# A change to a kernel

A Trainium2 kernel in Tile for eight cores. Each change is traced through the code before it is run; then its result is given, and at the end why.

## The inputs

From the reference program:

~~~python
kernel_name = 'mk_adj_resnorm_d2_adj_512_8be6e3'
def setup_float32(seed: int = 0):
    np.random.seed(seed)
    _w = jnp.asarray
    def _rec_inputs():
        import jax
        import jax.numpy as jnp
        _gk = jax.random.key(0)
        x = -0.001547 + 1.001 * jax.random.normal(jax.random.fold_in(_gk, 1), (128, 128, 512), jnp.float32)
        _w = (1.0 + jnp.arange(128, dtype=jnp.float32)) ** -0.5
        _w = _w / _w.mean()
        _pij = jnp.clip(0.125 * _w[:, None] * _w[None, :], 0.0, 1.0)
        _a = jax.random.uniform(jax.random.fold_in(_gk, 2), (128, 128)) < _pij
        _a = jnp.logical_or(_a, jnp.swapaxes(_a, -1, -2))
        _a = jnp.logical_or(_a, jnp.eye(128, dtype=bool))
        _af = _a.astype(jnp.float32)
        _af = _af * jax.random.uniform(jax.random.fold_in(_gk, 3), (128, 128), jnp.float32, 0.05, 0.237401)
        adj = _af
        return x, adj
    x, adj = _rec_inputs()
    def _L0_gnn_setup():
        import jax, jax.numpy as jnp
        import numpy as np
        key = jax.random.key(0)
        k1, k2, k3, k4 = jax.random.split(key, 4)
        B, D, N = (4, 128, 512)
        scale = 1.0 / np.sqrt(2 * D)
        x = jax.random.normal(k1, (B, D, N), dtype=jnp.float32)
        W1 = jax.random.normal(k2, (D, D), dtype=jnp.float32) * scale
        W2 = jax.random.normal(k3, (D, D), dtype=jnp.float32) * scale
        b = jax.random.normal(k4, (D,), dtype=jnp.float32) * scale
        return {'x': x, 'W1': W1, 'W2': W2, 'b': b}
    _L0_gnn_all = _L0_gnn_setup()
    _L0_gnn_in = {k: v for k, v in _L0_gnn_all.items() if k in ('b', )}
    del _L0_gnn_all
    def _L1_gnn_setup():
        import jax, jax.numpy as jnp
        import numpy as np
        B, N, D, H = (16, 1025, 512, 8)
        LN_EPS = 1e-05
        def _make_mask(key, n):
            n_proto = n - 1
            adj = jax.random.bernoulli(key, 0.03, (n_proto, n_proto)).astype(jnp.float32)
            adj = jnp.clip(adj + adj.T + jnp.eye(n_proto, dtype=jnp.float32), 0.0, 1.0)
            mask = jnp.zeros((n, n), dtype=jnp.float32)
            mask = mask.at[0, :].set(1.0).at[:, 0].set(1.0)
            mask = mask.at[1:, 1:].set(adj)
            return mask
        key = jax.random.key(0)
        ks = jax.random.split(key, 7)
        s = 1.0 / np.sqrt(D)
        return {'x': jax.random.normal(ks[0], (B, N, D), dtype=jnp.float32), 'w_qkv': jax.random.uniform(ks[1], (D, 3 * D), dtype=jnp.float32, minval=-s, maxval=s), 'w_proj': jax.random.uniform(ks[2], (D, D), dtype=jnp.float32, minval=-s, maxval=s), 'b_proj': jnp.zeros((D,), dtype=jnp.float32), 'ln_gamma': jnp.ones((D,), dtype=jnp.float32), 'ln_beta': jnp.zeros((D,), dtype=jnp.float32), 'attn_mask': _make_mask(ks[3], N)}
    _L1_gnn_all = _L1_gnn_setup()
    _L1_gnn_in = {k: v for k, v in _L1_gnn_all.items() if k in ('w_qkv', 'w_proj', 'b_proj', 'ln_gamma', 'ln_beta', )}
    del _L1_gnn_all
    return {
        "x": x,
        "adj": adj,
        "L0_gnn_b": _L0_gnn_in["b"],
        "L1_gnn_w_qkv": _L1_gnn_in["w_qkv"],
        "L1_gnn_w_proj": _L1_gnn_in["w_proj"],
        "L1_gnn_b_proj": _L1_gnn_in["b_proj"],
        "L1_gnn_ln_gamma": _L1_gnn_in["ln_gamma"],
        "L1_gnn_ln_beta": _L1_gnn_in["ln_beta"],
    }
def setup_inputs():
    return {k: jnp.asarray(v).astype(jnp.bfloat16) for k, v in setup_float32(0).items()}
~~~

## The kernel

This version passes the check below.

~~~python
import concourse.bass as bass
import concourse.tile as tile
from concourse import mybir
from concourse.libnrt import PhysicalAddress, fabric_of
from concourse.masks import make_identity
N_CORES = 8
NODE = 128
BPC = 16
NP = BPC // 2
CHUNKS = [2] * 4 + [1] * 8
T = 128
D = 512
H = 8
HD = 64
EPS = 1e-5
NEG = -1e30
GRAM_MAX = (74 / 64) ** 4
WV_MAX = 512.0
BF = mybir.dt.bfloat16
F32 = mybir.dt.float32
ACTF = mybir.ActivationFunctionType
ALU = mybir.AluOpType
AX = mybir.AxisListType
ENG = mybir.EngineType
def input_shard_spec():
    return {"x": (("core_a", "core_b", "hbm"), None, None)}
def kernel(tc, ins, outs):
    nc = tc.nc
    x = ins["x"]
    adj = ins["adj"]
    w_qkv = ins["L1_gnn_w_qkv"]
    w_proj = ins["L1_gnn_w_proj"]
    b_proj = ins["L1_gnn_b_proj"]
    gamma = ins["L1_gnn_ln_gamma"]
    beta = ins["L1_gnn_ln_beta"]
    out = outs[0]
    out_v = out.rearrange("(r b) n d -> n r b d", r=N_CORES)
    x_v = x.rearrange("b n d -> n b d")
    fabric = fabric_of("TRN2")
    phys_of = {PhysicalAddress.from_phys(k).to_logical(): k for k in range(NODE)}
    from contextlib import ExitStack
    with ExitStack() as es:
        pool = lambda name, bufs, **kw: es.enter_context(tc.tile_pool(name=name, bufs=bufs, **kw))
        const = pool("const", 1)
        keep = pool("keep", 1)
        work = pool("work", 2)
        small = pool("small", 4)
        PS = bass.MemoryType.PSUM
        ps_t = pool("ps_t", 1, space=PS)
        ps_mm = pool("ps_mm", 3, space=PS)
        ps_s = pool("ps_s", 2, space=PS)
        ps_o = pool("ps_o", 1, space=PS)
        land = const.tile([128, N_CORES - 1, BPC, D], BF, name="land")
        nc.scalar.preload_act_table_set("natural_log_exp_and_others")
        wqkv = const.tile([128, 4, 3 * D], BF, name="wqkv")
        wv_ = w_qkv.rearrange("(k p) f -> p k f", p=128)
        adj_t = const.tile([128, 128], BF, name="adj_t")
        wp = const.tile([128, 4, D], BF, name="wp")
        bp_bc = const.tile([128, D], BF, name="bp_bc")
        g_bc = const.tile([128, D], BF, name="g_bc")
        be_bc = const.tile([128, D], BF, name="be_bc")
        xs = [keep.tile([128, 2, D], BF, name=f"x{p}") for p in range(NP)]
        def load_x(p):
            nc.sync.dma_start(out=xs[p][:], in_=x_v[:, 2 * p:2 * p + 2, :])
        def load_w(c):
            fs = slice(c * D, (c + 1) * D)
            nc.sync.dma_start(out=wqkv[:, :, fs], in_=wv_[:, :, fs])
        load_x(0)
        nc.scalar.dma_start(out=adj_t[:], in_=adj[:, :])
        load_w(0)
        load_w(1)
        load_w(2)
        load_x(1)
        nc.sync.dma_start(out=be_bc[:], in_=beta[None, :].to_broadcast([128, D]))
        load_x(2)
        nc.sync.dma_start(out=wp[:], in_=w_proj.rearrange("(k p) f -> p k f", p=128))
        load_x(3)
        for t, src in ((bp_bc, b_proj), (g_bc, gamma)):
            nc.sync.dma_start(out=t[:], in_=src[None, :].to_broadcast([128, D]))
        for p in range(4, NP):
            load_x(p)
        ident = const.tile([128, 128], BF, name="ident")
        make_identity(nc, ident[:])
        mneg = const.tile([128, 4, 128], BF, name="mneg")
        m01 = const.tile([128, 4, 128], BF, name="m01")
        def mask_transpose():
            tpa = ps_mm.tile([128, 4, 128], BF, name="mm")
            nc.tensor.transpose(tpa[:, 0, :], adj_t[:], ident[:])
            return tpa
        def make_m01(tpa):
            for j in range(4):
                nc.vector.tensor_scalar(out=m01[:, j, :], in0=tpa[:, 0, :], scalar1=0.0, scalar2=None,
                                        op0=ALU.not_equal)
        def make_mneg():
            for j in range(4):
                nc.vector.tensor_scalar(out=mneg[:, j, :], in0=adj_t[:], scalar1=0.0, scalar2=NEG,
                                        op0=ALU.is_equal, op1=ALU.mult)
        def warm_up(n):
            ps = ps_s.tile([128, 4, 128], F32, name="s")
            for i in range(n):
                nc.tensor.matmul(ps[:, i % 4, :], lhsT=ident[:], rhs=ident[:], start=True, stop=True)
        eps_t = const.tile([128, 1], F32, name="eps_t")
        nc.vector.memset(eps_t[:], EPS)
        ones = const.tile([1, 128], BF, name="ones")
        nc.vector.memset(ones[:], 1.0)
        def mean_var(src, mv):
            st = small.tile([128, 6], F32, name="st")
            nc.vector.bn_stats(out=st[:], in_=src)
            nc.vector.bn_aggr(out=mv, in_=st[:])
        def rstd(var, k, tag, scale=1.0):
            rs = small.tile([128, k], F32, name=f"rs_{tag}")
            nc.scalar.activation(out=rs[:], in_=var, func=ACTF.Ln, bias=eps_t[:], scale=scale)
            nc.scalar.activation(out=rs[:], in_=rs[:], func=ACTF.Exp, scale=-0.5)
            return rs
        def stats(src, tag):
            mv = small.tile([128, 2], F32, name=f"mv_{tag}")
            mean_var(src, mv[:])
            return mv, rstd(mv[:, 1:2], 1, tag)
        x1s, xTs, qks, vs = {}, {}, {}, {}
        st1 = {}
        def ln1_stats(p):
            mv = small.tile([128, 2, 2], F32, name="mv_1")
            for u in range(2):
                mean_var(xs[p][:, u, :], mv[:, u, :])
            st1[p] = mv
        def ln1_rstd(p):
            st1[p] = st1[p], rstd(st1[p][:, :, 1], 2, "1")
        def ln1_norm(p):
            mv, rs = st1[p]
            for u in range(2):
                x1 = work.tile([128, D], BF, name="x1", bufs=8)
                nc.vector.tensor_scalar(out=x1[:], in0=xs[p][:, u, :], scalar1=mv[:, u, 0:1],
                                        scalar2=rs[:, u:u + 1], op0=ALU.subtract, op1=ALU.mult)
                x1s[2 * p + u] = x1
        def add_beta(b):
            nc.gpsimd.tensor_tensor(out=xs[b // 2][:, b % 2, :], in0=x1s[b][:], in1=be_bc[:], op=ALU.add)
        psum = {}
        def x_transpose(b, early=False):
            tp = (ps_mm if early else ps_t).tile([128, 4, 128], BF, name="mm" if early else "tp")
            for k in range(4):
                nc.tensor.transpose(tp[:, k, :], x1s[b][:, k * 128:(k + 1) * 128], ident[:])
            psum["xT", b] = tp
        def x_copy(b):
            xT = work.tile([128, 4, T], BF, name="xT", bufs=5)
            nc.vector.tensor_copy(xT[:], psum.pop(("xT", b))[:])
            xTs[b] = xT
        def qk_mm(b, c):
            ps = ps_mm.tile([128, 4, T], F32, name="mm")
            for j in range(4):
                m = 4 * c + j
                for k in range(4):
                    nc.tensor.matmul(ps[:, j, :], lhsT=wqkv[:, k, m * 128:(m + 1) * 128],
                                     rhs=xTs[b][:, k, :], start=(k == 0), stop=(k == 3))
            psum["qk", b, c] = ps
        def qk_copy(b, c, copy=nc.scalar.copy):
            if c == 0:
                qks[b] = work.tile([128, 8, T], BF, name="qk", bufs=5)
            copy(out=qks[b][:, 4 * c:4 * c + 4, :], in_=psum.pop(("qk", b, c))[:])
        def v_mm(b):
            ps = ps_mm.tile([128, D], F32, name="mm")
            for k in range(4):
                nc.tensor.matmul(ps[:], lhsT=xTs[b][:, k, :],
                                 rhs=wqkv[:, k, 2 * D:3 * D], start=(k == 0), stop=(k == 3))
            psum["v", b] = ps
        def v_copy(b):
            v = work.tile([128, H, HD + 1], BF, name="v", bufs=4)
            nc.gpsimd.memset(v[:, :, HD:HD + 1], 1.0)
            nc.scalar.copy(out=v[:, :, 0:HD], in_=psum.pop(("v", b))[:].rearrange("p (h d) -> p h d", h=H))
            vs[b] = v
        ets, obs, oTs = {}, {}, {}
        def scores(b, pe_mask=False):
            qk = qks[b]
            ss = [ps_s.tile([128, 4, 128], F32, name="s") for _ in range(2)]
            if pe_mask:
                for par in range(2):
                    nc.tensor.matmul(ss[par][:], lhsT=ident[:], rhs=mneg[:], start=True, stop=False)
            for j in range(4):
                for par in range(2):
                    lo = par * HD
                    nc.tensor.matmul(ss[par][:, j, :], lhsT=qk[lo:lo + HD, 4 + j, :],
                                     rhs=qk[lo:lo + HD, j, :], start=not pe_mask,
                                     stop=not pe_mask or j == 3)
            psum["s", b] = ss
            ets[b] = [None, None]
        def exp(b, par):
            if ("s", b) in psum:
                e = work.tile([128, 4, 128], BF, name="e", bufs=4)
                nc.scalar.activation(out=e[:], in_=psum["s", b][par][:], func=ACTF.Exp, scale=HD ** -0.5)
                ets[b][par] = e
        def mask(b, par):
            if ("s", b) in psum:
                e = ets[b][par]
                nc.gpsimd.tensor_tensor(out=e[:], in0=e[:], in1=m01[:], op=ALU.mult)
        def scores_safe(b, pe_mask=False):
            qk = qks[b]
            ets[b] = []
            for par in range(2):
                lo = par * HD
                sc = ps_s.tile([128, 4, 128], F32, name="s")
                nc.tensor.matmul(sc[:], lhsT=ident[:], rhs=mneg[:], start=True, stop=False)
                for j in range(4):
                    nc.tensor.matmul(sc[:, j, :], lhsT=qk[lo:lo + HD, j, :],
                                     rhs=qk[lo:lo + HD, 4 + j, :], start=False, stop=(j == 3))
                nmx = small.tile([128, 4], F32, name="nmx")
                nc.vector.tensor_reduce(out=nmx[:], in_=sc[:], axis=AX.X, op=ALU.max)
                nc.vector.tensor_scalar(out=nmx[:], in0=nmx[:], scalar1=-(HD ** -0.5), scalar2=None,
                                        op0=ALU.mult)
                e = work.tile([128, 4, 128], BF, name="e", bufs=4)
                for j in range(4):
                    nc.scalar.activation(out=e[:, j, :], in_=sc[:, j, :], func=ACTF.Exp,
                                         bias=nmx[:, j:j + 1], scale=HD ** -0.5)
                tp = ps_t.tile([128, 4, 128], BF, name="tp")
                for j in range(4):
                    nc.tensor.transpose(tp[:, j, :], e[:, j, :], ident[:])
                nc.vector.tensor_copy(e[:], tp[:])
                ets[b].append(e)
        def attn_v(b):
            o = ps_o.tile([128, 2, 512], F32, name="o")
            ov = o[:, :, 0:4 * (HD + 1)].rearrange("p a (j d) -> p a j d", d=HD + 1)
            for par in range(2):
                for j in range(4):
                    nc.tensor.matmul(ov[:, par, j, :], lhsT=ets[b][par][:, j, :], rhs=vs[b][:, 2 * j + par, :],
                                     start=True, stop=True)
            psum["o", b] = ov
        def o_norm(b):
            ov = psum.pop(("o", b))
            ob = work.tile([128, 4, 2, HD], BF, name="ob")
            rc = small.tile([128, 2, 4], F32, name="rc")
            nc.vector.reciprocal(out=rc[:], in_=ov[:, :, :, HD])
            nc.vector.tensor_tensor(out=ob[:].rearrange("p j a d -> p a j d"), in0=ov[:, :, :, 0:HD],
                                    in1=rc[:].unsqueeze(3).to_broadcast([128, 2, 4, HD]), op=ALU.mult)
            obs[b] = ob
        def o_transpose(b):
            tp = ps_t.tile([128, 4, 128], BF, name="tp")
            for k in range(4):
                nc.tensor.transpose(tp[:, k, :], obs[b][:, k, :, :].rearrange("p a d -> p (a d)"), ident[:])
            psum["oT", b] = tp
        def o_copy(b):
            oT = work.tile([128, 4, 128], BF, name="oT")
            nc.scalar.copy(out=oT[:], in_=psum.pop(("oT", b))[:])
            oTs[b] = oT
        def center_proj():
            mu = small.tile([128, 5], F32, name="mu")
            nc.vector.tensor_reduce(out=mu[:, 0:4], in_=wp[:], axis=AX.X, op=ALU.add)
            nc.vector.tensor_reduce(out=mu[:, 4:5], in_=bp_bc[:], axis=AX.X, op=ALU.add)
            nc.vector.tensor_scalar(out=mu[:], in0=mu[:], scalar1=1.0 / D, scalar2=None, op0=ALU.mult)
            for k in range(4):
                nc.vector.tensor_scalar(out=wp[:, k, :], in0=wp[:, k, :], scalar1=mu[:, k:k + 1], scalar2=None,
                                        op0=ALU.subtract)
            nc.vector.tensor_scalar(out=bp_bc[:], in0=bp_bc[:], scalar1=mu[:, 4:5], scalar2=None,
                                    op0=ALU.subtract)
        st = {}
        def proj_mm(b, fused=False):
            ps = ps_mm.tile([128, D], F32, name="mm")
            if fused:
                nc.tensor.matmul(ps[:], lhsT=ones[:], rhs=bp_bc[0:1, :], start=True, stop=False)
            for k in range(4):
                nc.tensor.matmul(ps[:], lhsT=oTs[b][:, k, :], rhs=wp[:, k, :], start=(k == 0 and not fused),
                                 stop=(k == 3))
            psum["p", b] = ps
        def o1_add(b):
            o1 = work.tile([128, D], BF, name="o1")
            nc.vector.tensor_tensor(out=o1[:], in0=psum.pop(("p", b))[:], in1=bp_bc[:], op=ALU.add)
            st["o1", b] = o1
        def o1_of(b):
            return st["o1", b] if ("o1", b) in st else psum["p", b]
        def o1_square(b):
            n = work.tile([128, D], BF, name="n")
            sq = small.tile([128, 1], F32, name="sq")
            nc.scalar.activation(out=n[:], in_=o1_of(b)[:], func=ACTF.Square, accum_out=sq[:])
            st["n", b], st["sq", b] = n, sq
        def s1_add(b):
            eng = nc.gpsimd if ("o1", b) in st else nc.vector
            s1 = work.tile([128, D], BF, name="s1")
            eng.tensor_tensor(out=s1[:], in0=o1_of(b)[:], in1=xs[b // 2][:, b % 2, :], op=ALU.add)
            st["s1", b] = s1
        def rstd2(b):
            st["r2", b] = rstd(st["sq", b][:], 1, "2", scale=1.0 / D)
        def n_scale(b):
            n, rs = st["n", b], st["r2", b]
            if ("o1", b) in st:
                nc.vector.tensor_scalar(out=n[:], in0=o1_of(b)[:], scalar1=rs[:], scalar2=None, op0=ALU.mult)
            else:
                nc.scalar.activation(out=n[:], in_=o1_of(b)[:], func=ACTF.Copy, scale=rs[:])
        def n_gamma(b):
            n = st["n", b]
            nc.vector.tensor_tensor(out=n[:], in0=n[:], in1=g_bc[:], op=ALU.mult)
        def y_stats(b):
            n = st["n", b]
            nc.vector.tensor_tensor(out=n[:], in0=n[:], in1=st["s1", b][:], op=ALU.add)
            mv = small.tile([128, 2], F32, name="mv_3")
            mean_var(n[:], mv[:])
            st["mv", b] = mv
        def rstd3(b):
            st["r3", b] = rstd(st["mv", b][:, 1:2], 1, "3")
        def out_norm(b):
            nc.vector.tensor_scalar(out=xs[b // 2][:, b % 2, :], in0=st["n", b][:], scalar1=st["mv", b][:, 0:1],
                                    scalar2=st["r3", b][:], op0=ALU.subtract, op1=ALU.mult)
        def gather(c, b0, nb, ot):
            cs = slice(b0, b0 + nb)
            for arm in tc.SwitchCoreId([ENG.Pool, ENG.SP], n=NODE):
                r = arm.logical % N_CORES
                base = arm.logical - r
                dst = PhysicalAddress.from_phys(phys_of[base])
                m = lambda pa: fabric.reachable_engines(pa.rid, pa.se_id, dst.rid, dst.se_id)
                if r:
                    cc.remote_dma(land[:, r - 1, cs, :], ot, remote_sem=cc.sems[c],
                                  pid=dst.pnc, routing_id=dst.rid, dma_engine_mask=m(arm.pa))
                else:
                    if c == 0:
                        cc.wait_entry_barrier(synchronizes=[land[:]])
                    total = sum(m(PhysicalAddress.from_phys(phys_of[base + q])).bit_count()
                                for q in range(1, N_CORES))
                    cc.wait_inc(cc.sems[c], total, acquire=[land[:, :, cs, :]])
                    for b in range(b0, b0 + nb):
                        nc.sync.dma_start(out=out_v[:, 1:, b, :], in_=land[:, :, b, :])
                    nc.sync.dma_start(out=out_v[:, 0, cs, :], in_=ot)
        gram = [const.tile([128, 4, 128], BF, name=f"gram{c}") for c in range(2)]
        halves = const.tile([128, 3], F32, name="halves")
        wv_sq = const.tile([128, 4], F32, name="wv_sq")
        def gram_of(c):
            ps = ps_s.tile([128, 4, 128], F32, name="s")
            for j in range(4):
                for k in range(4):
                    w = wqkv[:, k, c * D + j * 128:c * D + (j + 1) * 128]
                    nc.tensor.matmul(ps[:, j, :], lhsT=w, rhs=w, start=(k == 0), stop=(k == 3))
            for lo in (0, HD):
                nc.vector.tensor_copy(gram[c][lo:lo + HD, :, lo:lo + HD], ps[lo:lo + HD, :, lo:lo + HD])
        def guard_init():
            for c in range(2):
                nc.gpsimd.memset(gram[c][:], 0.0)
            nc.gpsimd.memset(halves[:], 0.0)
            nc.gpsimd.memset(halves[0:HD, 0:1], 1.0)
            nc.gpsimd.memset(halves[HD:128, 1:2], 1.0)
            nc.gpsimd.memset(halves[:, 2:3], GRAM_MAX / WV_MAX)
        def wv_squares():
            for k in range(4):
                junk = work.tile([128, D], BF, name="n")
                nc.scalar.activation(out=junk[:], in_=wqkv[:, k, 2 * D:3 * D], func=ACTF.Square,
                                     accum_out=wv_sq[:, k:k + 1])
        def guard_flag():
            ps = ps_s.tile([128, 4, 128], F32, name="s")
            for j in range(4):
                nc.tensor.matmul(ps[:, j, :], lhsT=gram[0][:, j, :], rhs=gram[1][:, j, :], start=True, stop=True)
            sq = work.tile([128, 4, 128], BF, name="e", bufs=4)
            nc.scalar.activation(out=sq[:], in_=ps[:], func=ACTF.Square)
            return sq
        def guard_end(sq):
            part = small.tile([128, 4], F32, name="part")
            nc.vector.tensor_reduce(out=part[:], in_=sq[:], axis=AX.X, op=ALU.add)
            return part
        def guard_last(part):
            ps = ps_s.tile([128, 512], F32, name="s")
            for c in range(2):
                nc.tensor.matmul(ps[0:1, 4 * c:4 * c + 4], lhsT=halves[:, c:c + 1], rhs=part[:], start=True, stop=True)
            for k in range(4):
                nc.tensor.matmul(ps[0:1, 8:9], lhsT=halves[:, 2:3], rhs=wv_sq[:, k:k + 1], start=(k == 0), stop=(k == 3))
            worst = small.tile([1, 1], F32, name="worst")
            nc.vector.tensor_reduce(out=worst[:], in_=ps[0:1, 0:9], axis=AX.X, op=ALU.max)
            flag = const.tile([1, 1], mybir.dt.int32, name="flag")
            nc.vector.tensor_scalar(out=flag[:], in0=worst[:], scalar1=GRAM_MAX, scalar2=None,
                                    op0=ALU.is_le)
            return flag
        chunk_of = [(c, i, n) for c, n in enumerate(CHUNKS) for i in range(n)]
        def send(b):
            c, i, n = chunk_of[b]
            if i == n - 1:
                b0 = b - n + 1
                gather(c, b0, n, xs[b // 2][:, b0 % 2:b0 % 2 + n, :])
        def pipeline(scores_of):
            for t in range(BPC - 2):
                lag = t - 2
                scores_of(t)
                if t >= 1:
                    o_norm(t - 1)
                if lag >= 1:
                    send(lag - 1)
                exp(t, 0)
                if lag >= 0:
                    o1_add(lag)
                mask(t, 0)
                qk_mm(t + 2, 0)
                if lag >= 0:
                    o1_square(lag)
                if t + 4 < BPC:
                    if t % 2 == 0:
                        ln1_stats(t // 2 + 2)
                if t % 2 == 1 and t + 3 < BPC:
                    ln1_norm(t // 2 + 2)
                exp(t, 1)
                if t >= 1:
                    o_transpose(t - 1)
                if lag >= 0:
                    s1_add(lag)
                mask(t, 1)
                if lag >= 0:
                    rstd2(lag)
                qk_copy(t + 2, 0)
                if t >= 1:
                    o_copy(t - 1)
                qk_mm(t + 2, 1)
                if lag >= 0:
                    n_scale(lag)
                    n_gamma(lag)
                if t + 3 < BPC:
                    x_transpose(t + 3)
                    x_copy(t + 3)
                if lag >= 0:
                    y_stats(lag)
                qk_copy(t + 2, 1)
                v_mm(t + 1)
                if t % 2 == 0 and t + 4 < BPC:
                    ln1_rstd(t // 2 + 2)
                if t >= 1:
                    proj_mm(t - 1)
                if lag >= 0:
                    rstd3(lag)
                v_copy(t + 1)
                if lag >= 0:
                    out_norm(lag)
                add_beta(t + 2)
                attn_v(t)
                if t == 0:
                    center_proj()
            b = BPC - 2
            scores_of(b, True)
            o_norm(b - 1)
            send(b - 3)
            exp(b, 0)
            o1_add(b - 2)
            o1_square(b - 2)
            exp(b, 1)
            o_transpose(b - 1)
            s1_add(b - 2)
            rstd2(b - 2)
            o_copy(b - 1)
            scores_of(b + 1, True)
            n_scale(b - 2)
            n_gamma(b - 2)
            v_mm(b + 1)
            exp(b + 1, 0)
            y_stats(b - 2)
            exp(b + 1, 1)
            attn_v(b)
            o_norm(b)
            proj_mm(b - 1)
            v_copy(b + 1)
            rstd3(b - 2)
            o_transpose(b)
            out_norm(b - 2)
            send(b - 2)
            o_copy(b)
            o1_add(b - 1)
            attn_v(b + 1)
            o1_square(b - 1)
            s1_add(b - 1)
            o_norm(b + 1)
            proj_mm(b, True)
            rstd2(b - 1)
            o_transpose(b + 1)
            o_copy(b + 1)
            n_scale(b - 1)
            n_gamma(b - 1)
            o1_square(b)
            s1_add(b)
            proj_mm(b + 1, True)
            y_stats(b - 1)
            rstd2(b)
            n_scale(b)
            rstd3(b - 1)
            n_gamma(b)
            out_norm(b - 1)
            send(b - 1)
            y_stats(b)
            o1_square(b + 1)
            s1_add(b + 1)
            rstd2(b + 1)
            n_scale(b + 1)
            rstd3(b)
            n_gamma(b + 1)
            out_norm(b)
            send(b)
            y_stats(b + 1)
            rstd3(b + 1)
            out_norm(b + 1)
            send(b + 1)
        def arm(scores_of):
            nonlocal cc
            with tc.collective(replica_groups=[list(range(N_CORES))], shared_outs=[land[:]],
                               sems=len(CHUNKS)) as cc:
                with tc.manual_schedule(engines={ENG.PE, ENG.DVE, ENG.Activation, ENG.Pool}):
                    pipeline(scores_of)
        cc = None
        guard_init()
        with tc.manual_schedule(engines={ENG.PE, ENG.DVE, ENG.Activation}):
            warm_up(28)
            ln1_stats(0)
            ln1_rstd(0)
            ln1_norm(0)
            tpa = mask_transpose()
            x_transpose(0, True)
            x_copy(0)
            gram_of(0)
            make_m01(tpa)
            x_transpose(1, True)
            x_copy(1)
            qk_mm(0, 0)
            qk_copy(0, 0)
            wv_squares()
            gram_of(1)
            qk_mm(0, 1)
            qk_copy(0, 1)
            sq = guard_flag()
            qk_mm(1, 0)
            qk_copy(1, 0)
            v_mm(0)
            v_copy(0)
            ln1_stats(1)
            ln1_rstd(1)
            part = guard_end(sq)
            ln1_norm(1)
            qk_mm(1, 1)
            qk_copy(1, 1)
            flag = guard_last(part)
            x_transpose(2, True)
            x_copy(2)
            add_beta(0)
            add_beta(1)
        state = (x1s, xTs, qks, vs)
        saved = [dict(d) for d in state]
        fast = nc.values_load(flag[0:1, 0:1], min_val=0, max_val=1)
        with tc.If(fast) as cmp:
            nc.vector.tensor_scalar(out=mneg[:], in0=m01[:], scalar1=-NEG, scalar2=NEG, op0=ALU.mult, op1=ALU.add)
            arm(scores)
        for d, o in zip(state, saved):
            d.clear()
            d.update(o)
        for d in (psum, st, ets, obs, oTs):
            d.clear()
        with cmp.Else():
            make_mneg()
            arm(scores_safe)
~~~

## The check

Each version is built for the chip and then run in the instruction-level simulator with its race detector on. The run must end, and the outputs must be finite and agree with the reference within bounds. A version can fail by a data race, a semaphore race, a deadlock, NaN or inf, wrong values, a read of memory that it has not written, or a refusal by the build. The simulator fills memory that was never written with NaN and refuses most reads of bytes that still belong to an earlier tile. Tile gives a tile its slot at its first write; tiles of one tag take their slots in the order in which the code first writes them, while other ready work may be reordered; a deadlock over slots is found when the kernel is built.

## Change 1, to the kernel above

~~~diff
--- before.py
+++ after.py
@@ -371,33 +371,30 @@
             for t in range(BPC - 2):
                 lag = t - 2
                 scores_of(t)
+                if lag >= 0:
+                    o1_add(lag)
+                    o1_square(lag)
+                    s1_add(lag)
                 if t >= 1:
                     o_norm(t - 1)
-                if lag >= 1:
-                    send(lag - 1)
                 exp(t, 0)
-                if lag >= 0:
-                    o1_add(lag)
                 mask(t, 0)
                 qk_mm(t + 2, 0)
-                if lag >= 0:
-                    o1_square(lag)
-                if t + 4 < BPC:
-                    if t % 2 == 0:
-                        ln1_stats(t // 2 + 2)
+                if lag >= 1:
+                    out_norm(lag - 1)
+                    send(lag - 1)
+                if t % 2 == 0 and t + 4 < BPC:
+                    ln1_stats(t // 2 + 2)
                 if t % 2 == 1 and t + 3 < BPC:
                     ln1_norm(t // 2 + 2)
                 exp(t, 1)
+                mask(t, 1)
                 if t >= 1:
                     o_transpose(t - 1)
-                if lag >= 0:
-                    s1_add(lag)
-                mask(t, 1)
+                    o_copy(t - 1)
                 if lag >= 0:
                     rstd2(lag)
                 qk_copy(t + 2, 0)
-                if t >= 1:
-                    o_copy(t - 1)
                 qk_mm(t + 2, 1)
                 if lag >= 0:
                     n_scale(lag)
@@ -416,25 +413,24 @@
                 if lag >= 0:
                     rstd3(lag)
                 v_copy(t + 1)
-                if lag >= 0:
-                    out_norm(lag)
                 add_beta(t + 2)
                 attn_v(t)
                 if t == 0:
                     center_proj()
             b = BPC - 2
             scores_of(b, True)
-            o_norm(b - 1)
-            send(b - 3)
-            exp(b, 0)
             o1_add(b - 2)
             o1_square(b - 2)
+            s1_add(b - 2)
+            o_norm(b - 1)
+            exp(b, 0)
             exp(b, 1)
+            out_norm(b - 3)
+            send(b - 3)
             o_transpose(b - 1)
-            s1_add(b - 2)
+            scores_of(b + 1, True)
+            o_copy(b - 1)
             rstd2(b - 2)
-            o_copy(b - 1)
-            scores_of(b + 1, True)
             n_scale(b - 2)
             n_gamma(b - 2)
             v_mm(b + 1)
@@ -446,36 +442,36 @@
             proj_mm(b - 1)
             v_copy(b + 1)
             rstd3(b - 2)
+            attn_v(b + 1)
+            o1_add(b - 1)
             o_transpose(b)
             out_norm(b - 2)
             send(b - 2)
             o_copy(b)
-            o1_add(b - 1)
-            attn_v(b + 1)
             o1_square(b - 1)
             s1_add(b - 1)
             o_norm(b + 1)
             proj_mm(b, True)
             rstd2(b - 1)
             o_transpose(b + 1)
-            o_copy(b + 1)
             n_scale(b - 1)
             n_gamma(b - 1)
+            o_copy(b + 1)
+            y_stats(b - 1)
             o1_square(b)
             s1_add(b)
             proj_mm(b + 1, True)
-            y_stats(b - 1)
             rstd2(b)
             n_scale(b)
             rstd3(b - 1)
             n_gamma(b)
             out_norm(b - 1)
             send(b - 1)
+            o1_square(b + 1)
+            rstd2(b + 1)
             y_stats(b)
-            o1_square(b + 1)
+            n_scale(b + 1)
             s1_add(b + 1)
-            rstd2(b + 1)
-            n_scale(b + 1)
             rstd3(b)
             n_gamma(b + 1)
             out_norm(b)
~~~

### Trace

1. The hunks, in order.
- Loop head: `o1_add(lag)`, `o1_square(lag)`, `s1_add(lag)` move up to just after `scores_of(t)` (tags o1, n, sq, s1; PSUM tag mm). `out_norm(lag - 1)` now stands before `send(lag - 1)`, one trip later than before. `mask(t, 1)` rises, and `o_copy(t - 1)` follows `o_transpose(t - 1)` (PSUM tag tp).
- Loop end: the old `out_norm(lag)` goes.
- Tail start: the same moves for 12, `out_norm(11)` is added, and `o_copy(b - 1)` moves from before `scores_of(b + 1, True)` to after it (tp).
- Tail end: `attn_v(b + 1)` and `o1_add(b - 1)` rise; `o_copy(b + 1)`, `y_stats(b - 1)`, `o1_square(b + 1)`, `rstd2(b + 1)`, `n_scale(b + 1)` are reordered (tags o, mm, tp, n, s1).

2. Does the early `o1_add(lag)` have its operand? Trip t runs `proj_mm(t - 1)`, so p(t-2) was issued in trip t-1. At t=2, p(0) comes from t=1; at t=13, p(11) comes from t=12. Popping it earlier frees an mm slot sooner. Closed by `proj_mm(t - 1)`.

3. Is every batch normalised and sent after its norm? lag-1 = 0 at t=3, when `rstd3(0)` ran at t=2. At t=13 it is 10. The tail has `out_norm(b - 3)` = 11, with `rstd3(11)` from t=13, then 12 to 15. Each `send` follows its `out_norm`; the two-batch chunks send on the odd batch, so both halves are written.

4. Does tag n, two slots, survive the longer life? At trip t `o1_square(lag)` takes a slot while n(lag-1) waits for its `out_norm` in the same trip. n(lag-2) ended at trip t-1. Two are live. In the tail n(12) opens beside n(11), and n(13) follows `out_norm(b - 3)`. n(15) needs n(13) free: `out_norm(b - 1)` precedes `o1_square(b + 1)`. This holds.

5. Does `s1_add(lag)` on Pool read a beta-added xs before `out_norm` overwrites it? `add_beta(t + 2)` did batch t-2 at trip t-4, or the prologue did it for 0 and 1; `out_norm(lag)` comes one trip later. s1 has two slots and s1(lag-1) ends in `y_stats`. In the tail, `s1_add(b + 1)` follows `y_stats(b)`, so s1(13) is already gone. No conflict.

6. tag tp has one slot (`ps_t = pool("ps_t", 1, space=PS)`). In the loop the order is `o_transpose(t - 1)`, `o_copy(t - 1)`, then `x_transpose(t + 3)`, `x_copy(t + 3)`: each is drained before the next. At the loop head `scores_of(t)` in the safe arm also takes tp; the previous user was x_transpose, copied in the trip before. Sound.

7. The tail start with tp. `o_transpose(b - 1)` fills tp with batch 13. The code then has `scores_of(b + 1, True)`, and only afterwards `o_copy(b - 1)`, the sole reader that frees it. Does scores_of touch tp? The fast arm's `scores` uses only ps_s, whose two slots `exp(14, 0)` and `exp(14, 1)` free beforehand. The fast arm passes this place.

8. The Else arm runs `arm(scores_safe)`, built even if the flag never selects it. For batch 15, par 0, `scores_safe` issues on PE the score matmuls, on ACT four Exp activations, then `tp = ps_t.tile(...)` and `nc.tensor.transpose(tp[:, j, :], e[:, j, :], ident[:])`. That transpose needs the slot held by batch 13 until `o_copy(13)`, an ACT copy. `tc.manual_schedule(engines={ENG.PE, ENG.DVE, ENG.Activation, ENG.Pool})` keeps ACT in written order, so `o_copy(13)` stands behind the par 1 Exps of batch 15. Those need the par 1 matmuls, which on PE stand behind the par 0 transposes. The cycle is: par 0 transpose, o_copy(13), par 1 Exp, par 1 matmul, par 0 transpose. Could ACT overtake? The Trainium skill states that ScalarE's queue is strict FIFO and that TensorE's matmuls stay in program order. Nothing breaks the cycle. The old order placed `o_copy(b - 1)` before this call.

9. The remaining tail. `attn_v(b + 1)` needs the o slot that `o_norm(b)` freed above it. `o_transpose(b + 1)` follows `o_copy(b)`, and no scores call intervenes. `n_scale(b + 1)` follows `rstd2(b + 1)`, in order. Nothing more is found.

10. The one fault is the slot cycle in step 8. It holds on every schedule the manual order allows, and it lies in the arm the flag may not even choose, but the slot assignment of both arms is made at build. The forecast is a deadlock over the tp slot, reported while the kernel is being built.

Verdict before the run: it deadlocks (chance of passing: 4 in 100).

### Result

The version deadlocked.

~~~text
concourse.bass_interp.DeadlockException: Deadlock detected!
Tile tp_7688 (needed by I-7689, InstMatmult from kernel.py::214) is waiting for a slot of tag 'tp' (without tag= or offset=, a tile's tag is its name) of pool 'ps_t' (bufs=1); all of that tag's slots are held by tp_7669.
If the tiles on a line above must be live at the same time, raise bufs= for their tag or give some of them another tag.
Core 0, ins I-7690, InstMatmult from kernel.py::214 deadlocked waiting for instruction I-7689, InstMatmult from kernel.py::214 to start in instruction I-7690
Core 0, ins I-7691, InstMatmult from kernel.py::214 deadlocked waiting for instruction I-7689, InstMatmult from kernel.py::214 to start in instruction I-7691
Core 0, ins I-7693, InstTensorCopy from kernel.py::215 deadlocked waiting for instruction I-7690, InstMatmult from kernel.py::214 to complete in instruction I-7693
Core 0, ins I-7693, InstTensorCopy from kernel.py::215 deadlocked waiting for instruction I-7691, InstMatmult from kernel.py::214 to complete in instruction I-7693
Core 0, ins I-7693, InstTensorCopy from kernel.py::215 deadlocked waiting for instruction I-7689, InstMatmult 
~~~

## Trying a fix

Step 8 found this. The waiting tp_7688 is the probability transpose tile of `scores_safe(15)`, first written by I-7689 at line 214 and drained by I-7693 at line 215; the holder tp_7669 is batch 13's `o_transpose` tile. `o_copy(b - 1)` must precede `scores_of(b + 1, True)`.

~~~diff
--- before.py
+++ after.py
@@ -429,6 +429,6 @@
             send(b - 3)
             o_transpose(b - 1)
+            o_copy(b - 1)
             scores_of(b + 1, True)
-            o_copy(b - 1)
             rstd2(b - 2)
             n_scale(b - 2)
~~~

The copy of batch 13 now stands on ScalarE before batch 15's exponentials, so the single tp slot is empty when `scores_safe(15)` asks for it. The later pairs, `o_transpose(b)` with `o_copy(b)` and `o_transpose(b + 1)` with `o_copy(b + 1)`, have no scores call between them. Tags n and s1 peak at two live tiles and mm stays within three. A second slot cycle hidden behind the first is the remaining risk, and none appears in a recount. Chance of passing: 93 in 100.

The patched version passed the check.

The run confirms that the tail builds and that both arms get their slots; the patched version was not run on a chip. One count in the try is too high: in the written order each `y_stats` reads its s1 tile before the next `s1_add` is written, so tag s1 peaks at one live tile, and only n at two. The patch cures the fault with one swapped pair. It gives up one part of the change: the written place of batch 13's `o_copy` after the scores of batch 15, which only the safe arm could not bear. The other moves passed together, and no run tested one alone.

## Why change 1 failed

The rule that decides comes from the code: a pool with one slot per tag, filled by a tile whose only reader is written after a call that takes the same tag, while `tc.manual_schedule` keeps the written order on PE and ACT and so keeps that reader behind work that stands behind the call's waiting tile. Before the change, `o_copy(b - 1)` stood ahead of `scores_of(b + 1, True)` and emptied the slot in time.

On a chip. The build stops while the instructions are being ordered, so no program exists and nothing reaches a chip.

The trace in hindsight. The forecast was right, by the right cause, and step 8 decided it.

One side claim is too wide. Step 6 says of the loop head: "the previous user was x_transpose". At t=0 there is none, because the prologue's `x_transpose(0, True)` to `x_transpose(2, True)` use `ps_mm`; for t=1 to 13 it holds, the last being `x_transpose(15)` from t=12. Its conclusion stands.

The result settles that the Else arm's slots are checked when the kernel is built, as step 10 supposed. The other moves, in steps 2 to 5 and 9, also stand in the patched version, which passed.

To carry over. When a copy that frees a one-slot tile is moved past a call, expand that call in every variant that can be passed in, here `scores` and `scores_safe`, and check whether any takes the same tag while written order on the engines keeps the copy behind it.
